# Adjacency conversion during packing: one quarter of each row tile divided between the scalar and vector engines, with the conversion semaphores recounted

A Trainium2 kernel in raw Bass, reviewed for correctness before it was run.

## The reference

~~~python
import numpy as np
import jax
import jax.numpy as jnp
def _softmax(x, axis=-1):
    return jax.nn.softmax(x, axis=axis)
def _gelu(x):
    return jax.nn.gelu(x, approximate=True)
def _silu(x):
    return jax.nn.silu(x)
def _sigmoid(x):
    return jax.nn.sigmoid(x)
def _layernorm(x, axis=-1, eps=1e-05):
    m = jnp.mean(x, axis=axis, keepdims=True)
    v = jnp.var(x, axis=axis, keepdims=True)
    return (x - m) / jnp.sqrt(v + eps)
def _scatter_add(tgt, idx, src, axis=0):
    return tgt.at[idx].add(src)
def _segment_sum(src, seg, n):
    return jax.ops.segment_sum(src, seg, n)
kernel_name = 'mk_adj_preln_d2_adj_r2_c1e627'
def setup_inputs(seed: int=0):
    np.random.seed(seed)
    _w = jnp.asarray
    def _rec_inputs():
        import jax
        import jax.numpy as jnp
        _gk = jax.random.key(seed)
        x = -0.000929 + 1 * jax.random.normal(jax.random.fold_in(_gk, 1), (8192, 128), jnp.float32)
        _w = (1.0 + jnp.arange(8192, dtype=jnp.float32)) ** (-0.5)
        _w = _w / _w.mean()
        _pij = jnp.clip(0.000244141 * _w[:, None] * _w[None, :], 0.0, 1.0)
        _a = jax.random.uniform(jax.random.fold_in(_gk, 2), (8192, 8192)) < _pij
        adj = _a.astype(jnp.int32)
        return (x, adj)
    x, adj = _rec_inputs()
    def _L0_gnn_setup():
        import jax, jax.numpy as jnp
        import numpy as np
        NEG_INF = -1000000000.0
        key = jax.random.key(seed)
        k1, k2, k3, k4 = jax.random.split(key, 4)
        N, Fin, Fout = (4096, 128, 128)
        h = jax.random.normal(k1, (N, Fin), dtype=jnp.float32)
        adj = jax.random.randint(k2, (N, N), 0, 2, dtype=jnp.int32)
        W = jax.random.normal(k3, (Fin, Fout), dtype=jnp.float32) * (1.0 / np.sqrt(Fin))
        a = jax.random.normal(k4, (2 * Fout,), dtype=jnp.float32) * (1.0 / np.sqrt(2 * Fout))
        return {'h': h, 'adj': adj, 'W': W, 'a': a}
    _L0_gnn_all = _L0_gnn_setup()
    _L0_gnn_in = {k: v for k, v in _L0_gnn_all.items() if k in ('W', 'a')}
    del _L0_gnn_all
    def _L1_gnn_setup():
        import jax, jax.numpy as jnp
        import numpy as np
        N = 4096
        D_IN = 128
        D_OUT = 128
        ALPHA = 0.2
        NEG = -9000000000000000.0
        key = jax.random.key(seed)
        k1, k2, k3, k4 = jax.random.split(key, 4)
        input = jax.random.normal(k1, (N, D_IN), dtype=jnp.float32)
        adj = jax.random.randint(k2, (N, N), 0, 2, dtype=jnp.int32)
        lim_w = 1.414 * np.sqrt(6.0 / (D_IN + D_OUT))
        W = jax.random.uniform(k3, (D_IN, D_OUT), jnp.float32, -lim_w, lim_w)
        lim_a = 1.414 * np.sqrt(6.0 / (2 * D_OUT + 1))
        a = jax.random.uniform(k4, (2 * D_OUT, 1), jnp.float32, -lim_a, lim_a)
        return {'input': input, 'adj': adj, 'W': W, 'a': a}
    _L1_gnn_all = _L1_gnn_setup()
    _L1_gnn_in = {k: v for k, v in _L1_gnn_all.items() if k in ('W', 'a')}
    del _L1_gnn_all
    return {'x': x, 'adj': adj, 'L0_gnn_W': _L0_gnn_in['W'], 'L0_gnn_a': _L0_gnn_in['a'], 'L1_gnn_W': _L1_gnn_in['W'], 'L1_gnn_a': _L1_gnn_in['a']}
def reference(x, adj, L0_gnn_W, L0_gnn_a, L1_gnn_W, L1_gnn_a):
    import jax
    import jax.numpy as jnp
    def _L0_gnn_ref(h, adj, W, a):
        import jax, jax.numpy as jnp
        import numpy as np
        NEG_INF = -1000000000.0
        Fout = W.shape[1]
        Wh = h @ W
        a1, a2 = (a[:Fout], a[Fout:])
        s_key = Wh @ a1
        s_qry = Wh @ a2
        e = jax.nn.leaky_relu(s_qry[:, None] + s_key[None, :], negative_slope=0.2)
        scores = jnp.where(adj > 0, e, jnp.float32(NEG_INF))
        attention = jax.nn.softmax(scores, axis=1)
        h_prime = attention @ Wh
        return jax.nn.elu(h_prime)
    def _L1_gnn_ref(input, adj, W, a):
        import jax, jax.numpy as jnp
        import numpy as np
        N = 4096
        D_IN = 128
        D_OUT = 128
        ALPHA = 0.2
        NEG = -9000000000000000.0
        h = input @ W
        a1 = a[:D_OUT, 0]
        a2 = a[D_OUT:, 0]
        e = (h @ a1)[:, None] + (h @ a2)[None, :]
        e = jnp.where(e > 0, e, ALPHA * e)
        e = jnp.where(adj > 0, e, NEG)
        attention = jax.nn.softmax(e, axis=1)
        h_prime = attention @ h
        return jax.nn.elu(h_prime)
    h = jnp.maximum(_layernorm(x, axis=-1), 0.0)
    x = x + _L0_gnn_ref(h, adj, L0_gnn_W, L0_gnn_a)
    h = jnp.maximum(_layernorm(x, axis=-1), 0.0)
    x = x + _L1_gnn_ref(h, adj, L1_gnn_W, L1_gnn_a)
    return x
_drawn_inputs = setup_inputs
def setup_inputs(seed=0):
    import zlib
    import numpy as np
    out = dict(_drawn_inputs(seed))
    spreads = {}
    factors = {}
    for name, (base, spread) in spreads.items():
        noise = np.random.default_rng([zlib.crc32(name.encode()), seed]).standard_normal(out[name].shape)
        drawn = base * np.exp(spread * noise) if base else spread * noise
        out[name] = jnp.asarray(drawn.astype(out[name].dtype))
    for name, factor in factors.items():
        out[name] = (out[name] * factor).astype(out[name].dtype)
    return out
~~~

## The kernel before

This version passed the check below.

Parts that the change does not touch are left out, as marked.

~~~python
from contextlib import ExitStack
import numpy as np
import concourse.bass as bass
from concourse import mybir
from concourse.alu_op_type import AluOpType as ALU
ACT = mybir.ActivationFunctionType
AX = mybir.AxisListType
F32 = mybir.dt.float32
BF16 = mybir.dt.bfloat16
I32 = mybir.dt.int32
U16 = mybir.dt.uint16
P = 128
WORD = 16
NW = P // WORD
FIND = 8
DEAL = 6
OPENING = ((1, 16), (2, 8), (3, 5), (2, 8), (4, 3), (4, 3))
Q, SLIM = 4, 2
CELLS = 16
RING = 4
CH = 4
EPS = 1e-5
ALPHA = 0.2
MASKED = -1e30
FLOOR = -1e28
BLOCK_CODE = 1 << WORD
CONSTANTS = 7
class Chain:
    def __init__(self, eng, sem):
        self.eng, self.sem, self.n = eng, sem, 0
    def done(self, ins):
        ins.then_inc(self.sem, 1)
        self.n += 1
    def wait(self):
        self.eng.wait_ge(self.sem, self.n)
    def link(self, ins):
        self.done(ins)
        self.wait()
    def restart(self):
        if self.n:
            self.wait()
            self.eng.sem_clear(self.sem)
            self.n = 0
def gat_two_layers(nc, x, adj, W0, a0, W1, a1, ident_c, code_c, bitmask_c, block_c, lane_c, iota_c, before_c, out):
    N, F = x.shape
    T = N // P
    T2 = T // 2
    NC2 = T // CH // 2
    LD = 4
    LW = N // LD
    LB = LW // P
    VW = F + 3
    QC, KC, ONE = F, F + 1, F + 2
    VS = VW + 1
    opening = [o for k, o in enumerate(OPENING) if sum(n for n, _ in OPENING[:k + 1]) <= T]
    first_alike = sum(n for n, _ in opening)
    NO = len(opening)
    NP = NO + (T - first_alike) // Q
    SL = max(-(-T // g) * g for g in [SLIM, DEAL] + [g for _, g in opening])
    PW = NW + 1
    NG = -(-T // SLIM)
    table = nc.dram_tensor("value_table", [N, VS], F32, kind="Internal").ap()
    x1 = nc.dram_tensor("x_between_layers", [N, F], F32, kind="Internal").ap()
    layer_in, layer_out = [x, x1], [x1, out]
    with ExitStack() as ctx:
        def sb(name, shape, dt=F32):
            return ctx.enter_context(nc.sbuf_tensor(name, shape, dt))
        def sem(name):
            return ctx.enter_context(nc.semaphore(name))
        def sem2(name):
            return [sem(f"{name}{i}") for i in range(2)]
        ident = sb("ident", [P, P])
        ones = sb("ones", [P, P])
        code_f = sb("code_f", [P, NW])
        code = sb("code", [P, NW], BF16)
        bitmask = sb("bitmask", [P, P], U16)
        blockcode = sb("blockcode", [P, T])
        lane = sb("lane", [P, 1])
        iota = sb("iota", [P, P])
        lanes_before = sb("lanes_before", [P, P])
        Wx = [sb(f"Wx{l}", [P, F + 2]) for l in range(2)]
        acol = [sb(f"acol{l}", [P, 2]) for l in range(2)]
        WT = sb("WT", [P, P])
        xin = sb("xin", [P, 2, CH, F])
        stat = sb("stat", [P, 2, 4, CH])
        hrow = sb("hrow", [P, 2, CH, F])
        vrow = sb("vrow", [P, 2, CH, VS])
        vsum = sb("vsum", [P, CH, VS])
        qcol = sb("qcol", [P, T])
        sumrep = sb("sumrep", [P, VS])
        gathered = sb("gathered", [P, max(RING * CELLS * VS, LD * LW)])
        rows = gathered[:, 0:RING * CELLS * VS].rearrange("p (r c w) -> p r c w", r=RING, c=CELLS)
        adj_in = gathered[:, 0:LD * LW].bitcast(I32).rearrange("p (k n) -> p k n", k=LD)
        occ = sb("occ", [P, T])
        occ01 = sb("occ01", [P, T])
        base = sb("base", [P, T])
        cnt = sb("cnt", [P, 2])
        top = sb("top", [P, NW, FIND])
# ... lines 99 to 127 left out
        gsum = scratch[0:1, 3 * FIND * P:]
        a01 = pr[:, :, :].rearrange("p b c -> p (b c)")[:, 0:N // 2].bitcast(BF16).rearrange("p (k n) -> p k n", k=LD)
        hT = pr[:, :, 0:CH * P]
        kr = sb("kr", [P, 2, Q, P])
# ... lines 132 to 144 left out
        obuf = sb("obuf", [P, 2, Q, F])
        ps = ctx.enter_context(nc.psum_tensor("ps", [P, 8, 512], F32))
        kT = [ps[:, b, :].rearrange("p (t i) -> p t i", t=Q) for b in range(2)]
        mrep = kT
        qrep = [ps[:, 2 + b, :].rearrange("p (t i) -> p t i", t=Q) for b in range(2)]
        prod = [ps[:, 4 + 2 * b:6 + 2 * b, :].rearrange("p k (t w) -> p (k t) w", t=Q // 2)[:, :, 0:VW] for b in range(2)]
        s_const, s_memset, s_W, s_init = sem("s_const"), sem("s_memset"), sem("s_W"), sem("s_init")
        s_wt, s_wts, s_wa, s_was = sem("s_wt"), sem("s_wts"), sem("s_wa"), sem("s_was")
        s_cen, s_var, s_std = sem2("s_cen"), sem2("s_var"), sem2("s_std")
        s_xin, s_h, s_hT, s_hTs = sem2("s_xin"), sem2("s_h"), sem2("s_hT"), sem2("s_hTs")
        s_wh, s_vrow, s_q, s_vs, s_tab = sem2("s_wh"), sem2("s_vrow"), sem2("s_q"), sem2("s_vs"), sem2("s_tab")
        s_sum, s_sumrep = sem("s_sum"), sem("s_sumrep")
        s_adj = [sem(f"s_adj{i}") for i in range(LD)]
        s_conv = [sem(f"s_conv{i}") for i in range(LD)]
        s_pack = [sem(f"s_pack{i}") for i in range(LD)]
        s_code, s_cntT, s_occ, s_cnt = sem2("s_code"), sem2("s_cntT"), sem("s_occ"), sem("s_cnt")
        s_relu, s_place, s_dist, s_lane, s_items, s_dealt = sem("s_relu"), sem("s_place"), sem("s_dist"), sem("s_lane"), sem("s_items"), sem("s_dealt")
        s_slots, s_packed = sem("s_slots"), sem("s_packed")
        s_idx, s_rows, s_zq = [[sem(f"{n}{r}") for r in range(RING)] for n in ("s_idx", "s_rows", "s_zq")]
        s_kr, s_kT, s_mb, s_mrep = [[sem(f"{n}{r}") for r in range(RING)] for n in ("s_kr", "s_kT", "s_mb", "s_mrep")]
        s_d, s_p, s_pv, s_fall, s_corr = [[sem(f"{n}{r}") for r in range(RING)] for n in ("s_d", "s_p", "s_pv", "s_fall", "s_corr")]
        s_qb, s_qrep, s_hmin, s_em, s_fin = sem("s_qb"), sem("s_qrep"), sem("s_hmin"), sem("s_em"), sem("s_fin")
        s_xres, s_out = sem2("s_xres"), sem2("s_out")
        s_held = sem("s_held")
        s_vchain, s_gchain = sem("s_vchain"), sem("s_gchain")
        class Tiles:
            def __init__(self, p):
                if isinstance(p, int) and p < NO:
                    self.first, (self.n, self.G) = sum(n for n, _ in opening[:p]), opening[p]
                else:
                    self.first, self.n, self.G = p * Q - (NO * Q - first_alike), Q, SLIM
            def cells(self, flat):
                return flat[:, 0:self.n * self.G * P].rearrange("p (t s i) -> p t s i", t=self.n, s=self.G)
        def each_set(eng, body):
            p = 0
            while p < NP:
                rounds = (NP - 2 - p) // RING if p > NO else 0
                if rounds < 1:
                    body(p, Tiles(p), p % RING, p % 2)
                    p += 1
                    continue
                with eng.Fori(0, rounds) as j:
                    for i in range(p, p + RING):
                        body(j * RING + i, Tiles(j * RING + i), i % RING, i % 2)
                p += rounds * RING
        def half(p):
            return p // 2
        def registers(eng, name, start):
            regs = [eng.alloc_register(f"{name}{r}") for r in range(RING)]
            for r in regs:
                eng.reg_mov(r, start)
            return regs
        def chunk(dram, c):
            return dram[bass.ds(c * (CH * P), CH * P), :].rearrange("(q p) f -> p q f", p=P)
        def credit(eng, *sems):
            for s in sems:
                eng.sem_inc(s, 1)
        def hold(eng, s, value):
            eng.wait_ge(s, value)
            eng.sem_inc(s_held, 1)
        block = ctx.enter_context(nc.Block())
        @block.sync
        def _(sp):
            for dst, src in ((ident, ident_c), (code_f, code_c), (bitmask, bitmask_c), (blockcode, block_c),
                             (lane, lane_c), (iota, iota_c), (lanes_before, before_c)):
                sp.dma_start(dst[:, :], src).then_inc(s_const, 16)
            for l, (W, a) in enumerate(((W0, a0), (W1, a1))):
                sp.dma_start(Wx[l][:, 0:F], W).then_inc(s_W, 16)
                with nc.allow_non_contiguous_dma(reason="256 numbers"):
                    sp.dma_start(acol[l][:, :], a.rearrange("(s p) -> p s", p=P)).then_inc(s_W, 16)
            def load_x(layer):
                with sp.Fori(0, NC2) as cc:
                    for b in range(2):
                        sp.wait_ge(s_cen[b], layer * NC2 + cc + 1)
                        sp.dma_start(xin[:, b], chunk(layer_in[layer], 2 * cc + b)).then_inc(s_xin[b], 16)
            def load_adj():
                with sp.Fori(0, T2) as tt:
                    for b in range(2):
                        t = 2 * tt + b
                        for k in range(LD):
                            sp.wait_ge(s_conv[k], t + 1)
                            sp.dma_start(adj_in[:, k], adj[bass.ds(t * P, P), k * LW:(k + 1) * LW]).then_inc(s_adj[k], 16)
            def rows_of(dram, S):
                return dram[bass.ds(S.first * P, S.n * P), :].rearrange("(t i) f -> i t f", t=S.n)
            def residual_and_store(layer):
                def store(p, b):
                    sp.wait_ge(s_fin, layer * NP + p + 3)
                    S = Tiles(p)
                    sp.dma_start(rows_of(layer_out[layer], S), obuf[:, b, 0:S.n]).then_inc(s_out[b], 16)
                def body(p, S, r, b):
                    sp.wait_ge(s_fin, layer * NP + p + 1)
                    sp.dma_start(xres[:, b, 0:S.n], rows_of(layer_in[layer], S)).then_inc(s_xres[b], 16)
                    if isinstance(p, int) and p == 0:
                        return
                    store(p - 1, 1 - b)
                each_set(sp, body)
                store(NP - 1, 1)
                for b in range(2):
                    sp.wait_ge(s_out[b], 16 * (NP // 2) * (layer + 1))
            load_x(0)
            load_adj()
            residual_and_store(0)
            load_x(1)
            residual_and_store(1)
        @block.gpsimd
        def _(pool):
            chain = Chain(pool, s_gchain)
            unit = registers(pool, "pool_unit", 1)
            def sum_values(layer):
                chain.link(pool.memset(vsum[:, :, :], 0.0))
                chain.restart()
                with pool.Fori(0, NC2) as cc:
                    for b in range(2):
                        pool.wait_ge(s_vrow[b], layer * NC2 + cc + 2)
                        ins = pool.tensor_tensor(vsum[:, :, 0:VW], vsum[:, :, 0:VW], vrow[:, b, :, 0:VW], ALU.add)
                        chain.link(ins)
                        pool.sem_inc(s_vs[b], 1)
                    chain.restart()
            def gather(layer):
                for b in range(2):
                    pool.wait_ge(s_tab[b], 16 * NC2 * (layer + 1))
                def gather_group(S, r, g):
                    u = pool.snap(unit[r])
                    hold(pool, s_pv[r], u)
                    c = S.n * S.G
                    pool.tensor_copy(idxs[:, r, 0:c].rearrange("p (t s) -> p t s", t=S.n),
                                     idx[:, bass.ds(S.first, S.n), bass.ds(g * S.G, S.G)]).then_inc(s_idx[r], 1)
                    n = [pool.value_load(nslots[0:1, bass.ds(S.first + i, 1)], min_val=1, max_val=T) for i in range(S.n)]
# ... lines 273 to 299 left out
        def _(act):
            unit = registers(act, "act_unit", 1)
            landed = registers(act, "act_landed", 0)
            def project(layer):
# ... lines 304 to 314 left out
                def values(cc, b):
                    c = layer * NC2 + cc
                    if isinstance(c, int):
                        if c:
                            act.wait_ge(s_tab[b], 16 * c)
                    else:
                        with act.If(c > 0):
                            hold(act, s_tab[b], 16 * c)
# ... lines 323 to 343 left out
            def attend(layer):
# ... lines 345 to 375 left out
                    act.wait_ge(s_qrep, layer * NP + p + 1)
                    score(p, S, r, b, 0)
                    if not (isinstance(p, int) and p == NP - 1):
                        spread_query(Tiles(p + 1), 1 - b)
                def elu_exponential(p, S, b):
                    act.wait_ge(s_hmin, layer * NP + p + 1)
                    act.activation(hmin[:, b, 0:S.n], hmin[:, b, 0:S.n], ACT.Exp).then_inc(s_em, 1)
                def body(p, S, r, b):
                    if isinstance(p, int) and p == 0:
                        spread_query(S, 0)
                        first_score(p, S, r, b)
                        return
                    r1, b1, S1 = (r - 1) % RING, 1 - b, Tiles(p - 1)
                    if T <= S1.G:
                        first_score(p, S, r, b)
                        exponentials(S1, r1, b1)
                        elu_exponential(p - 1, S1, b1)
                        return
                    n = act.value_load(npair[0:1, bass.ds(p - 1, 1)], min_val=1, max_val=T)
                    with act.If(n > S1.G):
                        exponentials(S1, r1, b1)
                        later_groups(p - 1, S1, r1, b1, n)
                        first_score(p, S, r, b)
                    with act.Else():
                        first_score(p, S, r, b)
                        exponentials(S1, r1, b1)
                    elu_exponential(p - 1, S1, b1)
                each_set(act, body)
                r, b, S = (NP - 1) % RING, (NP - 1) % 2, Tiles(NP - 1)
                exponentials(S, r, b)
                if T > S.G:
                    n = act.value_load(npair[0:1, NP - 1:NP], min_val=1, max_val=T)
                    with act.If(n > S.G):
                        later_groups(NP - 1, S, r, b, n)
                elu_exponential(NP - 1, S, b)
            def pack():
                def lanes(t):
                    act.wait_ge(s_place, t + 1)
                    for s in range(FIND):
                        ins = act.activation(lane_dist[:, s, :], iota[:, :], ACT.Abs, bias=less_lane[:, s:s + 1])
                    ins.then_inc(s_dist, 1)
                    act.wait_ge(s_dist, t + 1)
                    act.activation(at_lane[:, :, :], lane_dist[:, :, :], ACT.Relu, bias=1.0, scale=-1.0).then_inc(s_lane, 1)
                def count(t, b):
                    act.wait_ge(s_occ, t + 1)
                    act.activation(occ01[:, :], occ[:, :], ACT.Sign, accum_out=cnt[:, b:b + 1]).then_inc(s_cnt, 1)
                def convert(t):
                    act.wait_ge(s_adj[1], 16 * (t + 1))
                    act.wait_ge(s_pack[1], t + 1)
                    act.activation(a01[:, 1, :], adj_in[:, 1, :], ACT.Relu).then_inc(s_relu, 1)
                    act.wait_ge(s_relu, t + 1)
                    act.activation(a01[:, 1, :], a01[:, 1, :], ACT.Sign).then_inc(s_conv[1], 1)
                convert(0)
                count(0, 0)
                convert(1)
                lanes(0)
                with act.Fori(0, T2 - 1) as j:
                    for i in (2, 3):
                        count(2 * j + i - 1, (i - 1) % 2)
                        convert(2 * j + i)
                        lanes(2 * j + i - 1)
                count(T - 1, 1)
                lanes(T - 1)
            credit(act, *s_hTs, *s_vrow, *s_q)
            project(0)
            pack()
            act.wait_ge(s_packed, 1)
            attend(0)
            project(1)
            attend(1)
        @block.vector
        def _(dve):
            chain = Chain(dve, s_vchain)
            unit = registers(dve, "dve_unit", 1)
            def init():
                dve.memset(ones[:, :], 1.0).then_inc(s_memset, 1)
                chain.done(dve.memset(vrow[:, :, :, VW - 1:VS], 1.0))
                chain.done(dve.memset(acc[:, :, :, :], 0.0))
                dve.wait_ge(s_const, 16 * CONSTANTS)
                chain.link(dve.tensor_copy(code[:, :], code_f[:, :]))
                dve.sem_inc(s_init, 1)
                for l in range(2):
                    dve.wait_ge(s_wt, l + 1)
                    dve.tensor_copy(WT[:, :], ps[:, 0, 0:P]).then_inc(s_wts, 1)
                    dve.wait_ge(s_wa, l + 1)
                    qh = 1 - l
                    dve.tensor_copy(Wx[l][:, F:F + 1], ps[:, 1, qh:qh + 1]).then_inc(s_was, 1)
                    dve.tensor_copy(Wx[l][:, F + 1:F + 2], ps[:, 1, 1 - qh:2 - qh]).then_inc(s_was, 1)
                chain.restart()
            def layernorm(layer):
                def centre(cc, b):
                    c = layer * NC2 + cc
                    xb, cb = xin[:, b], cen[:, b]
                    total, mean = stat[:, b, 3, :], stat[:, b, 0, :]
                    dve.wait_ge(s_h[b], c + 1)
                    dve.wait_ge(s_xin[b], 16 * (c + 1))
                    chain.link(dve.tensor_reduce(total, xb, AX.X, ALU.add))
                    chain.link(dve.tensor_scalar(mean, total, 1.0 / F, None, ALU.mult))
                    dve.tensor_tensor(cb, xb, stat[:, b, 0, :, None].to_broadcast([P, CH, F]), ALU.subtract).then_inc(s_cen[b], 1)
# ... lines 475 to 520 left out
            def dealt_at(e):
                return dealt[:, bass.ds(e * DEAL, DEAL), :]
            dealt_ps = ps[:, 4, 0:DEAL * PW].rearrange("p (s w) -> p s w", s=DEAL)
            def keep_dealt(t, e):
                chain.done(dve.tensor_scalar(words[:, bass.ds(t, 1), bass.ds(e * DEAL, DEAL), :].rearrange("p t s w -> p (t s) w"),
                                             dealt_at(e)[:, :, 0:NW], -1.0, float(2 ** WORD - 1), ALU.mult, ALU.add))
                chain.done(dve.tensor_copy(idx[:, bass.ds(t, 1), bass.ds(e * DEAL, DEAL)].rearrange("p t s -> p (t s)"),
                                           dealt_at(e)[:, :, NW]))
            def next_deal():
                chain.link(dve.tensor_scalar(to_slot[:, :], to_slot[:, :], -float(DEAL), None, ALU.add))
            def further_deals(t, b):
                n = dve.value_load(load[0:1, bass.ds(t, 1)], min_val=0, max_val=2 * T)
                chain.restart()
                with dve.If(n > FIND):
                    rounds = (dve.value_load(nfind[0:1, bass.ds(t, 1)], min_val=0, max_val=T) + FIND - 1) // FIND
                    deals = (dve.value_load(nslots[0:1, bass.ds(t, 1)], min_val=1, max_val=T) + DEAL - 1) // DEAL
                    with dve.If(deals > 1):
                        with dve.Fori(1, deals) as e:
                            next_deal()
                            send_items()
                            take_dealt()
                            chain.link(dve.tensor_copy(dealt_at(e), dealt_ps))
                            chain.restart()
                    if T > FIND:
                        with dve.If(rounds > 1):
                            with dve.Fori(1, rounds):
                                for w in range(NW):
                                    chain.done(dve.match_replace(codes[:, b, w, :], top[:, w, :], codes[:, b, w, :], 0.0))
                                more = cnt[:, b:b + 1]
                                chain.done(dve.tensor_scalar(more, more, -float(FIND), None, ALU.add))
                                chain.done(dve.tensor_scalar(rank[:, :], rank[:, :], float(FIND), None, ALU.add))
                                chain.wait()
                                places(b)
                                dve.tensor_tensor(at_lane[:, :, :], to_lane[:, :, None].to_broadcast([P, FIND, P]),
                                                  iota[:, None, :].to_broadcast([P, FIND, P]), ALU.is_equal).then_inc(s_lane, 1)
                                find(b)
                                chain.restart()
                                with dve.Fori(0, deals) as e:
                                    send_items()
                                    take_dealt()
                                    chain.done(dve.tensor_tensor(dealt_at(e), dealt_at(e), dealt_ps, ALU.add))
                                    next_deal()
                                    chain.restart()
                    with dve.If(deals > 1):
                        with dve.Fori(1, deals) as e:
                            keep_dealt(t, e)
                            chain.restart()
            def pack():
                def convert(t, k):
                    dve.wait_ge(s_adj[k], 16 * (t + 1))
                    dve.wait_ge(s_pack[k], t + 1)
                    dve.tensor_scalar(a01[:, k, :], adj_in[:, k, :], 0.0, None, ALU.is_gt).then_inc(s_conv[k], 1)
                def count_slots(t, b):
                    pc = ps[:, 2 + b, :]
                    dve.wait_ge(s_cntT[b], half(t) + 1)
                    with nc.allow_low_precision(reason="small whole numbers"):
                        chain.done(dve.tensor_reduce(nfind[0:1, bass.ds(t, 1)], pc[0:1, 0:P], AX.X, ALU.max))
                    chain.done(dve.tensor_scalar(total[:, 0:1], pc[0:1, P + 1:P + 2], float(P - 1), None, ALU.add))
                    chain.done(dve.tensor_copy(rank[:, :], pc[:, P:P + 1]))
                    chain.wait()
                    chain.link(dve.tensor_scalar(total[:, 1:2], total[:, 0:1], P.bit_length() - 1, None, ALU.logical_shift_right))
                    chain.link(dve.tensor_scalar(nslots[0:1, bass.ds(t, 1)], total[:, 1:2], 1.0, None, ALU.max))
                    chain.done(dve.scalar_tensor_tensor(load[0:1, bass.ds(t, 1)], total[:, 1:2], float(FIND - DEAL), nfind[0:1, bass.ds(t, 1)],
                                                        ALU.add, ALU.max))
                def keep_slots(t, b):
                    take_dealt()
                    chain.link(dve.tensor_copy(dealt_at(0), dealt_ps))
                    if T > min(FIND, DEAL):
                        further_deals(t, b)
                    keep_dealt(t, 0)
                def body(t, b, before, after):
                    pk = ps[:, 1 - b, 0:T * NW]
                    if after:
                        convert(t, 0)
                    if before:
                        for k in range(LD):
                            dve.wait_ge(s_pack[k], t + 1)
                        if not isinstance(t, int) or t > 1:
                            dve.wait_ge(s_cnt, t - 1)
                        dve.tensor_reduce(occ[:, :], pk.rearrange("p (c w) -> p c w", w=NW), AX.X, ALU.max).then_inc(s_occ, 1)
                        dve.wait_ge(s_occ, t)
                    if before:
                        chain.done(dve.scalar_tensor_tensor(base[:, :], occ[:, :], 0.0, blockcode[:, :], ALU.is_gt, ALU.mult))
                        chain.wait()
                        dve.tensor_tensor(codes[:, 1 - b], pk.rearrange("p (c w) -> p w c", w=NW),
                                          base[:, None, :].to_broadcast([P, NW, T]), ALU.add).then_inc(s_code[1 - b], 1)
                    if after:
                        convert(t, 2)
                    if before:
                        hold(dve, s_code[1 - b], half(t - 1) + 2)
                        if not (isinstance(t, int) and t == 1):
                            keep_slots(t - 2, b)
                        count_slots(t - 1, 1 - b)
                        places(1 - b)
                        dve.sem_inc(s_place, 1)
                        find(1 - b)
                        chain.wait()
                        send_items()
                    if after:
# ... lines 620 to 627 left out
                keep_slots(T - 1, 1)
                alike = [(first_alike, T, NO, Q, SLIM)] if NP > NO else []
                for t0, t1, p0, n, G in [(Tiles(p).first, Tiles(p).first + Tiles(p).n, p, Tiles(p).n, Tiles(p).G)
                                         for p in range(NO)] + alike:
# ... lines 632 to 645 left out
            def attend(layer):
# ... lines 647 to 659 left out
                def row_max(S, r, b, first):
# ... lines 661 to 664 left out
                    if first:
                        dve.memset(corr[:, b], 0.0).then_inc(s_fall[r], 1)
                        chain.link(dve.tensor_scalar(run, found[:, b, 0:S.n], FLOOR, None, ALU.max))
                    else:
                        chain.link(dve.tensor_tensor(new, found[:, b, 0:S.n], run, ALU.max))
                        dve.tensor_tensor(m_fall[:, b, 0:S.n], run, new, ALU.subtract).then_inc(s_fall[r], 1)
# ... lines 671 to 710 left out
                def body(p, S, r, b):
                    r1, b1, later = (r - 1) % RING, 1 - b, not (isinstance(p, int) and p == 0)
                    S1 = Tiles(p - 1) if later else None
                    mask_and_max(p, S, r, b, 0)
                    if later:
# ... lines 716 to 731 left out
                S = Tiles(NP - 1)
                normalise(S, (NP - 1) % RING, (NP - 1) % 2)
                add_residual(NP - 1, S, (NP - 1) % 2)
                chain.restart()
            credit(dve, *s_h, *s_cen, *s_conv, *s_code, s_fin, s_fin)
            init()
            layernorm(0)
# ... lines 739 to 746 left out
        def _(pe):
# ... lines 748 to 751 left out
                pe.wait_ge(s_memset, 1)
                pe.wait_ge(s_W, 16 * 4)
                for l in range(2):
                    if l:
                        pe.wait_ge(s_was, 2 * l)
                    pe.transpose(ps[:, 0, 0:P], Wx[l][:, 0:F], ident[:, :]).then_inc(s_wt, 1)
                    pe.wait_ge(s_wts, l + 1)
                    pe.matmul(ps[:, 1, 0:2], WT[:, :], acol[l][:, :], start=True, stop=True).then_inc(s_wa, 1)
                pe.wait_ge(s_was, 4)
            def project(layer):
                def transposes(cc, b):
                    c = layer * NC2 + cc
                    pe.wait_ge(s_h[b], c + 2)
                    pe.wait_ge(s_hTs[b], c + 1)
                    for q in range(CH):
                        ins = pe.transpose(ps[:, b, q * P:(q + 1) * P], hrow[:, b, q, :], ident[:, :])
                    ins.then_inc(s_hT[b], 1)
                def products(cc, b):
                    c = layer * NC2 + cc
                    pe.wait_ge(s_hTs[b], c + 2)
                    pe.wait_ge(s_vrow[b], c + 1)
                    for q in range(CH):
                        ins = pe.matmul(ps[:, 2 + 2 * b + q // 2, (q % 2) * 256:(q % 2) * 256 + F + 2],
                                        hT[:, b, q * P:(q + 1) * P], Wx[layer][:, :], start=True, stop=True)
                    ins.then_inc(s_wh[b], 1)
                transposes(0, 0)
                with pe.Fori(0, NC2 - 1) as cc:
                    transposes(cc, 1)
                    products(cc, 0)
                    transposes(cc + 1, 0)
                    products(cc, 1)
                transposes(NC2 - 1, 1)
                products(NC2 - 1, 0)
                products(NC2 - 1, 1)
                for b in range(2):
                    pe.wait_ge(s_vs[b], NC2 * (layer + 1) + 1)
                for q in range(CH):
                    ins = pe.matmul(ps[:, 7, 0:VW], ones[:, :], vsum[:, q, 0:VW], start=(q == 0), stop=(q == CH - 1))
                ins.then_inc(s_sum, 1)
                pe.wait_ge(s_sumrep, layer + 1)
            def pack():
                def words_of(t, b):
                    third = not isinstance(t, int) or t > 1
                    if third:
                        deal_out()
                    pe.wait_ge(s_code[b], half(t) + 1)
                    for k in range(LD):
                        pe.wait_ge(s_conv[k], t + 2)
                        for c in range(LB):
                            at = (k * LB + c) * NW
                            ins = pe.matmul(ps[:, b, at:at + NW], a01[:, k, c * P:(c + 1) * P], code[:, :],
                                            start=True, stop=True)
                        ins.then_inc(s_pack[k], 1)
                        if k == 0 and (third or t == 1):
                            counts_of(t - 1, 1 - b)
                        if k == 0 and third:
                            further_deals(t - 2)
                def counts_of(t, b):
                    pe.wait_ge(s_cnt, t + 1)
                    n = cnt[:, b:b + 1]
                    pe.transpose(ps[0:1, 2 + b, 0:P], n, ident[:, :])
                    pe.matmul(ps[:, 2 + b, P:P + 1], lanes_before[:, :], n, start=True, stop=True)
                    pe.matmul(ps[0:1, 2 + b, P + 1:P + 2], n, ones[:, 0:1], start=True, stop=True).then_inc(s_cntT[b], 1)
                def deal_out():
                    d, u = pe.snap(deal), pe.snap(turn)
                    pe.wait_ge(s_items, d)
                    pe.wait_ge(s_lane, u)
                    for s in range(FIND):
                        ins = pe.matmul(ps[:, 4, 0:DEAL * PW], at_lane[:, s, :], items[:, s].rearrange("p d w -> p (d w)"),
                                        start=(s == 0), stop=(s == FIND - 1))
                    ins.then_inc(s_dealt, 1)
                    pe.reg_add(deal, deal, 1)
                def further_deals(t):
                    if T <= min(FIND, DEAL):
                        pe.reg_add(turn, turn, 1)
                        return
                    n = pe.value_load(load[0:1, bass.ds(t, 1)], min_val=0, max_val=2 * T)
                    with pe.If(n > FIND):
                        rounds = (pe.value_load(nfind[0:1, bass.ds(t, 1)], min_val=0, max_val=T) + FIND - 1) // FIND
                        deals = (pe.value_load(nslots[0:1, bass.ds(t, 1)], min_val=1, max_val=T) + DEAL - 1) // DEAL
                        with pe.If(deals > 1):
                            with pe.Fori(1, deals):
                                deal_out()
                        pe.reg_add(turn, turn, 1)
                        if T > FIND:
                            with pe.If(rounds > 1):
                                with pe.Fori(1, rounds):
                                    with pe.Fori(0, deals):
                                        deal_out()
                                    pe.reg_add(turn, turn, 1)
                    with pe.Else():
                        pe.reg_add(turn, turn, 1)
                words_of(0, 0)
                words_of(1, 1)
                with pe.Fori(0, T2 - 1) as j:
# ... lines 847 to 853 left out
            def attend(layer):
# ... lines 855 to 888 left out
                each_set(pe, body)
            credit(pe, *s_hT, *s_pack, *s_pv)
            weights()
            project(0)
# ... lines 893 to 896 left out
def kernel(x, adj, L0_gnn_W, L0_gnn_a, L1_gnn_W, L1_gnn_a):
# ... lines 898 to 900 left out
    T = x.shape[0] // P
# ... lines 902 to 916 left out
    args = [nc.dram_tensor(k, a.shape, mybir.dt.from_np(a.dtype), kind="ExternalInput").ap() for k, a in arrays.items()]
    out = nc.dram_tensor("out_x", x.shape, F32, kind="ExternalOutput").ap()
    gat_two_layers(nc, *args, out)
    return run_bass_kernel_spmd(nc, [arrays], core_ids=[0]).results[0]["out_x"]
~~~

## The change

The packing phase turns each int32 adjacency tile, loaded in four column quarters, into 0/1 bf16 values for the bit-packing matmuls. Quarter 1 was converted by the scalar engine and the quarters passed to `convert(t, k)` by the vector engine, which carries most of the packing work. The change moves the upper half of quarter `SHARED = 2` to the scalar engine to relieve the vector engine. Both engines signal the same `s_conv[2]`, and `converted(k, tiles)` gives its two waiters, the loader and the packing matmuls, a count of two increments per tile.

~~~diff
--- before.py
+++ after.py
@@ -47,8 +47,9 @@
     T2 = T // 2
     NC2 = T // CH // 2
     LD = 4
     LW = N // LD
+    SHARED = 2
     LB = LW // P
     VW = F + 3
     QC, KC, ONE = F, F + 1, F + 2
     VS = VW + 1
@@ -188,8 +189,10 @@
                         body(j * RING + i, Tiles(j * RING + i), i % RING, i % 2)
                 p += rounds * RING
         def half(p):
             return p // 2
+        def converted(k, tiles):
+            return (2 if k == SHARED else 1) * tiles + 1
         def registers(eng, name, start):
             regs = [eng.alloc_register(f"{name}{r}") for r in range(RING)]
             for r in regs:
                 eng.reg_mov(r, start)
@@ -221,9 +224,9 @@
                 with sp.Fori(0, T2) as tt:
                     for b in range(2):
                         t = 2 * tt + b
                         for k in range(LD):
-                            sp.wait_ge(s_conv[k], t + 1)
+                            sp.wait_ge(s_conv[k], converted(k, t))
                             sp.dma_start(adj_in[:, k], adj[bass.ds(t * P, P), k * LW:(k + 1) * LW]).then_inc(s_adj[k], 16)
             def rows_of(dram, S):
                 return dram[bass.ds(S.first * P, S.n * P), :].rearrange("(t i) f -> i t f", t=S.n)
             def residual_and_store(layer):
@@ -419,13 +422,14 @@
                 def count(t, b):
                     act.wait_ge(s_occ, t + 1)
                     act.activation(occ01[:, :], occ[:, :], ACT.Sign, accum_out=cnt[:, b:b + 1]).then_inc(s_cnt, 1)
                 def convert(t):
-                    act.wait_ge(s_adj[1], 16 * (t + 1))
-                    act.wait_ge(s_pack[1], t + 1)
-                    act.activation(a01[:, 1, :], adj_in[:, 1, :], ACT.Relu).then_inc(s_relu, 1)
-                    act.wait_ge(s_relu, t + 1)
-                    act.activation(a01[:, 1, :], a01[:, 1, :], ACT.Sign).then_inc(s_conv[1], 1)
+                    for i, (k, part) in enumerate(((1, slice(0, LW)), (SHARED, slice(LW // 2, LW)))):
+                        act.wait_ge(s_adj[k], 16 * (t + 1))
+                        act.wait_ge(s_pack[k], t + 1)
+                        act.activation(a01[:, k, part], adj_in[:, k, part], ACT.Relu).then_inc(s_relu, 1)
+                        act.wait_ge(s_relu, 2 * t + i + 1)
+                        act.activation(a01[:, k, part], a01[:, k, part], ACT.Sign).then_inc(s_conv[k], 1)
                 convert(0)
                 count(0, 0)
                 convert(1)
                 lanes(0)
@@ -568,9 +572,10 @@
             def pack():
                 def convert(t, k):
                     dve.wait_ge(s_adj[k], 16 * (t + 1))
                     dve.wait_ge(s_pack[k], t + 1)
-                    dve.tensor_scalar(a01[:, k, :], adj_in[:, k, :], 0.0, None, ALU.is_gt).then_inc(s_conv[k], 1)
+                    part = slice(0, LW // 2 if k == SHARED else LW)
+                    dve.tensor_scalar(a01[:, k, part], adj_in[:, k, part], 0.0, None, ALU.is_gt).then_inc(s_conv[k], 1)
                 def count_slots(t, b):
                     pc = ps[:, 2 + b, :]
                     dve.wait_ge(s_cntT[b], half(t) + 1)
                     with nc.allow_low_precision(reason="small whole numbers"):
@@ -795,9 +800,9 @@
                     if third:
                         deal_out()
                     pe.wait_ge(s_code[b], half(t) + 1)
                     for k in range(LD):
-                        pe.wait_ge(s_conv[k], t + 2)
+                        pe.wait_ge(s_conv[k], converted(k, t + 1))
                         for c in range(LB):
                             at = (k * LB + c) * NW
                             ins = pe.matmul(ps[:, b, at:at + NW], a01[:, k, c * P:(c + 1) * P], code[:, :],
                                             start=True, stop=True)
~~~

## The check

The check is the build for the chip, then a run in the instruction-level simulator with its race detector on. The run must end, and the outputs must be finite and agree with the reference within bounds. The ways it can end:

A. it passes
B. a data race: two accesses to the same memory (SBUF, PSUM or DRAM) that nothing orders, a PSUM bank conflict among them
C. a semaphore race: a wait that different increments can meet, or an increment or clear that is not ordered with a wait and can change what the wait sees
D. deadlock or hang: instructions wait on each other for ever, whether the build finds the cycle, the simulator stops, or the run times out
E. NaN or inf turns up in an output or on the way
F. wrong values: finite, but they differ from the reference by more than the check allows
G. a read of memory that was never written or still holds another tile's data, or an access out of bounds
H. the build refuses the kernel: no space, an operand or instruction that the hardware rules do not allow, or a check of the builder such as low-precision accumulation
I. the chip stops the program with an error

## The review, before the run

With N = 8192, T is 64, LW is 2048 and the split falls at column 1024.

**Conversion counts.** `credit(dve, … *s_conv …)` puts 1 on each semaphore.
- Per tile, `s_conv[2]` now gets one increment from the vector `tensor_scalar` and one from the scalar engine's `Sign`.
- The loader of tile t waits for `converted(2, t)` = 2t+1, the credit plus t from each engine.
- The packing matmuls wait for `converted(2, t + 1)` = 2t+3, which is 3 for tile 0.
- Other quarters keep t+1 and t+2.

**Can one engine's surplus hide the other's absence?** This place deserves the least trust, because the two increments of a tile are not ordered with each other.
- Before the loader's wait at 2t+1, neither engine can convert tile t, since both wait `s_adj[k] >= 16 * (t + 1)`. At most 1 + t + t exists, so the wait needs every increment.
- At the matmul wait for 2t+3, an increment for tile t+1 needs `s_pack[2] >= t + 2`. PE raises that only after packing tile t, so again the available total equals the awaited value.
- Either engine may finish last, but the set that satisfies the wait is unique. A detector that joins all increments should accept it; one that objects to unordered producers would not.

**`s_relu`.** It rises twice per tile, and the waits are `2 * t + i + 1`: 1, 2 for tile 0 and 3, 4 for tile 1. The `i` is local to `convert` and does not disturb the outer `for i in (2, 3)`. The in-place `Sign` therefore still waits for its own `Relu`, as the Trainium skill's VectorE page requires for same-engine read-after-write.

**`adj_in[:, 2]`.** The vector engine reads 0:1024 and the scalar engine 1024:2048. The next DMA waits for both. The scalar signal sits on `Sign`, after the wait on `Relu`, so its input has been read by then.

**`a01[:, 2]`.** The written halves are disjoint. Both writers wait `s_pack[k] >= t + 1` before overwriting what PE read for tile t-1. `s_pack[k]` is attached to the last matmul of the quarter, and the TensorE page states that matmuls finish in program order.

**Aliases.** `a01` lies over `pr`, and `hT = pr[:, :, 0:CH * P]` shares its start. If `pr` is [P, 2, 2048], `hT[1]` covers words 2048–2559, exactly the vector half of quarter 2. The scalar half is words 2560–3071, clear of it. In any case the scalar stream finishes `project(0)` first. After packing, the scalar accesses reach attention through `s_conv`, PE, `s_pack`, the vector engine's waits on all quarters and `s_packed`.

**Deadlock.** The scalar order is count(t-1), convert(t), lanes(t-1).
- count(t-1) needs `s_occ >= t`. The vector engine gives that in body(t), after all four quarters of tile t-1 were packed.
- Hence both halves of tile t-1 are already converted, and the loader can bring quarter 2 of tile t without lanes(t-1).
- The vector `convert(t, 2)` comes after the same pack waits, so its load does not wait on a later scalar step.
- PE's deals and `counts_of` run before its quarter-1 and quarter-2 waits and gain no new dependency.
- At the start, tile 0 loads on credits alone. Both engines convert it, PE packs it, and body(1) releases count(0).

**Loop bounds.** Scalar `convert` covers 0, 1 and then 2 to 63. The final values are 129 on `s_conv[2]` and 128 on `s_relu`, and neither is cleared.

**Build, shapes and numerics.** The slices are contiguous, and the int32-to-bf16 `Relu` already existed for quarter 1. `Relu` then `Sign` gives the same 0/1 as `is_gt` on this 0/1 input. The new wait expressions are affine in the loop variable, like `16 * (t + 1)`. No memory is added, and all 2048 columns of the quarter are still written.

**Left open.** A left-out line could wait on `s_conv[2]` or `s_relu` with the old count. The two visible `s_conv` waiters are both updated, and nothing shown suggests a third.

Chances: A 85%, B 3%, C 6%, D 2%, E 0.5%, F 1%, G 0.5%, H 1.5%, I 0.5%.

Forecast: A.

## The result

The version passed the check.

## An earlier try

An earlier version of this change deadlocked:

~~~text
DeadlockException: Deadlock detected!
simulate(): machine quiescent with 42 timeline(s) still parked — deadlock:
  core 0 I-14521: parked on DeviceAcquire { device: Engine { engine: PE, component: WAIT_STAGE }, role: OTHER, parts: DeviceParts { mask: 65535, mode: 0 } }
  core 0 I-14521: parked on SemWait { wait: SyncWait { sync_type: semaphore, id: 139, ant_name: Some("s_conv1"), wait_mode: sem_ge_imm, wait_value: Some(2), wait_reg: None }, receive_overhead_ns: 29 }
  core 0 I-14522: parked on DeviceAcquire { device: Engine { engine: PE, component: WAIT_STAGE }, role: OTHER, parts: DeviceParts { mask: 65535, mode: 0 } }
  core 0 I-14523: parked on DeviceAcquire { device: Engine { engine: PE, component: WAIT_STAGE }, role: OTHER, parts: DeviceParts { mask: 65535, mode: 0 } }
  core 0 I-14524: parked on DeviceAcquire { device: Engine { engine: PE, component: WAIT_STAGE }, role: OTHER, parts: DeviceParts { mask: 65535, mode: 0 } }
  core 0 I-14525: parked on DeviceAcquire { device: Engine { engine: PE, component: WAIT_STAGE }, role: OTHER, parts: DeviceParts { mask: 65535, mode: 0 } }
[cut]
~~~

From that version to this one:

~~~diff
--- before.py
+++ after.py
@@ -423,18 +423,19 @@
                     act.wait_ge(s_occ, t + 1)
                     act.activation(occ01[:, :], occ[:, :], ACT.Sign, accum_out=cnt[:, b:b + 1]).then_inc(s_cnt, 1)
                 def convert(t):
                     for i, (k, part) in enumerate(((1, slice(0, LW)), (SHARED, slice(LW // 2, LW)))):
                         act.wait_ge(s_adj[k], 16 * (t + 1))
                         act.wait_ge(s_pack[k], t + 1)
                         act.activation(a01[:, k, part], adj_in[:, k, part], ACT.Relu).then_inc(s_relu, 1)
                         act.wait_ge(s_relu, 2 * t + i + 1)
                         act.activation(a01[:, k, part], a01[:, k, part], ACT.Sign).then_inc(s_conv[k], 1)
+                convert(0)
                 count(0, 0)
                 convert(1)
                 lanes(0)
                 with act.Fori(0, T2 - 1) as j:
                     for i in (2, 3):
                         count(2 * j + i - 1, (i - 1) % 2)
                         convert(2 * j + i)
                         lanes(2 * j + i - 1)
                 count(T - 1, 1)
~~~

## Which parts matter

Each of these was run through the same check:

- the change without its part at lines 225 to 225 (from `sp.wait_ge(s_conv[k], t + 1)`) of the kernel before: failed with a semaphore race ("SemaphoreRace: SP (I-17603) waits for semaphore $140 s_conv2 >= 2, which can be met by DVE (I-9353) (incremented it to 2) and also by Activation (I-5108) (incremented it to 3): on hardware the wait may pass after either.")
- the change without its part at lines 423 to 427 (from `act.wait_ge(s_adj[1], 16 * (t + 1))`) of the kernel before: deadlocked ("DeadlockException: Deadlock detected! / simulate(): machine quiescent with 42 timeline(s) still parked — deadlock: /   core 0 I-14516: parked on DeviceAcquire { device: Engine { engine: PE, component: WAIT_STAGE }, role: OTHER, parts: DeviceParts { mask: 65535, mode: 0 } }")
- the change without its part at lines 572 to 572 (from `dve.tensor_scalar(a01[:, k, :], adj_in[:, k, :], 0.0, None, ALU.is_gt)`) of the kernel before: failed with a data race ("RaceCondition: Single-core race (core 0) / WRITE(pr) without proper synchronization with prior op WRITE(pr) which is Activation instruction #147, but this WRITE is only synchronized with Activation instructions through #142. / Prior Instruction I-5114 : ACT Activation wait:S[s_pack2]>=1 out=[dt.bfloat16@pr_set+5120:[[8192, 128], [1, 1024]]] in=[dt.int32@gathered_set+5120:[[8448, 128], [1, 1024]], 0, 1, 0] func=ActivationFunctionType.Relu  update:S[s_relu]++1")

## Why

**The shared semaphore `s_conv[2]`.** It starts at the credit of 1, and each tile now adds one increment from the vector `tensor_scalar` and one from the scalar `Sign`.
- The loader of tile t waits for `converted(k, t)` = 2t+1. Before that load, both engines are held by `wait_ge(s_adj[k], 16 * (t + 1))`, so at most 1+2t can exist. The wait needs all of it.
- The matmuls wait for `converted(k, t + 1)` = 2t+3. An increment for tile t+1 needs `s_pack[2] >= t + 2`, which PE raises only after packing tile t. Again the total available equals the awaited value.

The run without the loader's new count shows the slip. Its old `t + 1` gives `s_conv2 >= 2` for tile 1, one short of the 3 that exist once both halves are done. The tool reports that the wait "can be met by DVE" and "also by Activation". On a chip the load could then overwrite a half that has not been read. The same slip in PE's wait was not run; by the count, tile 0 would wait for 2, and one engine alone could meet that.

**Both producers must be there.** Without the scalar engine's new part, `s_conv[2]` stops at 1+1 = 2 for tile 0. In code order, PE's `words_of(0, 0)` passes quarters 0 and 1 and then waits for 3. The loader of tile 1 also waits for 3. No instruction that can still be reached supplies the third increment: the vector engine's next one, in `convert(1, 2)`, needs `s_pack[2] >= 2`, which PE raises only after this wait. That run deadlocked; its printed lines show PE parked but not the semaphore, so the naming rests on the count.

**Disjoint halves.** `slice(0, LW // 2 if k == SHARED else LW)` keeps the vector engine out of columns 1024 to 2047. Without it the race detector reported two unordered writes of `pr`. The scalar instruction it names writes 1024 elements at `pr_set+5120`, and 5120 = 2·2048 + 1024 is the upper half of quarter 2. Its wait `s_pack2]>=1` is the t = 0 case of `act.wait_ge(s_pack[k], t + 1)`.

**The first tile.** The earlier try had no `convert(0)` before `count(0, 0)`. In code order:
- The scalar packing stream began with `count(0, 0)`, then `convert(1)`.
- PE's `words_of(0, 0)` waits for `s_conv[1]` at `converted(1, 1)` = 2, then packs and raises `s_pack[1]` to 2.
- The vector `body` for t = 1 waits for every `s_pack[k] >= 2`, and only then raises `s_occ`.

PE therefore waits for the scalar engine, which waits in `count(0, 0)` for `s_occ >= 1`. The vector engine cannot give that before PE packs. The tool names the first link: `s_conv1` with wait value 2. Nothing in that stream converted tile 0 at all. `convert(1)` could not have helped either: it needs `s_adj[1] >= 32`, whose load waits for the same `s_conv[1] >= 2`. Restoring `convert(0)` is the only difference between that version and the one that passed.

**The in-place `Sign`.** `s_relu` rises twice per tile, and `2 * t + i + 1` asks for exactly the `Relu` just issued. With the old `t + 1`, the second `Sign` of tile 0 would wait for 1, already reached by quarter 1. Not run.

**Values.** `Relu` then `Sign` gives 1 for a positive entry and 0 otherwise, as `is_gt` does. The run agreed with the reference.

**Not settled.** No run shows whether the change is faster. Some lines of the packing phase are not printed, so the claim that no other waiter uses the old counts rests on the pass rather than on reading.

## On a chip

The pass leaves open how long the two half-quarter conversions take on a chip and whether the vector engine really gains; nothing shown measures it. Which of the two engines finishes its half first should not matter to the waits on `s_conv[2]`, because each of the two printed waits asks for all the increments that can exist at that point.

## The review in hindsight

The forecast was right. The deciding step was the count for `s_conv[2]`: "At most 1 + t + t exists, so the wait needs every increment", together with the matching argument for 2t+3 through `s_pack[2] >= t + 2`. The review named this the place that deserves the least trust, and the run with the loader's old `t + 1` failed there with a semaphore race.

The disjoint halves were also checked, and the run with the full-width vector write confirmed that they matter. The printed offset `gathered_set+5120` agrees with its LW = 2048, and the 8192 bf16 elements per row at `pr_set` agree with the size it supposed for `pr`.

Its start-up trace, "Both engines convert it, PE packs it, and body(1) releases count(0)", covers the place where the earlier try deadlocked. It did not spell out that this depends on `convert(0)` standing before `count(0, 0)`, but nothing in it was wrong.

## What to carry to other kernels

When a second engine starts to increment a semaphore, recount every waiter: where the two engines' increments are not ordered with each other, the set of increments that satisfies each wait should be unique, as it is here, where each wait asks for all the increments that can exist at that point; otherwise it may pass after either producer. Check that the old producer's slice shrinks by exactly what the new one takes, in the same change. When a loop is peeled or its body rewritten, list the trips each engine really issues, starting with trip 0, and place the first trip before any wait that depends on its result.
